# First full kernel for group norm, per-head attention and a ConvNeXt block on a [2, 128, 32, 32] input, with hand-placed semaphores on all five engines

A Trainium2 kernel in raw Bass, reviewed for correctness before it was run.

## The reference

~~~python
import numpy as np
import jax
import jax.numpy as jnp
def _softmax(x, axis=-1):
    return jax.nn.softmax(x, axis=axis)
def _gelu(x):
    return jax.nn.gelu(x, approximate=True)
def _silu(x):
    return jax.nn.silu(x)
def _sigmoid(x):
    return jax.nn.sigmoid(x)
def _layernorm(x, axis=-1, eps=1e-05):
    m = jnp.mean(x, axis=axis, keepdims=True)
    v = jnp.var(x, axis=axis, keepdims=True)
    return (x - m) / jnp.sqrt(v + eps)
def _scatter_add(tgt, idx, src, axis=0):
    return tgt.at[idx].add(src)
def _segment_sum(src, seg, n):
    return jax.ops.segment_sum(src, seg, n)
kernel_name = 'mk_conv_preact_d2_conv_nchw256_r2_3f93f1'
def setup_inputs(seed: int=0):
    np.random.seed(seed)
    _w = jnp.asarray
    def _rec_inputs():
        import jax
        import jax.numpy as jnp
        _gk = jax.random.key(seed)
        x = -0.0005207 + 1.001 * jax.random.normal(jax.random.fold_in(_gk, 1), (2, 128, 32, 32), jnp.float32)
        return x
    x = _rec_inputs()
    def _L0_conv_setup():
        import jax, jax.numpy as jnp
        import numpy as np
        CHANNELS = 128
        HEADS = 8
        HEAD_DIM = CHANNELS // HEADS
        SCALE = HEAD_DIM ** (-0.5)
        key = jax.random.key(seed)
        ks = jax.random.split(key, 9)
        x = jax.random.normal(ks[0], (2, CHANNELS, 32, 32), dtype=jnp.float32)
        def w(k):
            bound = 1.0 / np.sqrt(HEAD_DIM)
            return jax.random.uniform(k, (HEADS, HEAD_DIM, HEAD_DIM), dtype=jnp.float32, minval=-bound, maxval=bound)
        def b(k):
            bound = 1.0 / np.sqrt(HEAD_DIM)
            return jax.random.uniform(k, (HEADS, HEAD_DIM), dtype=jnp.float32, minval=-bound, maxval=bound)
        return {'x': x, 'Wq': w(ks[1]), 'bq': b(ks[2]), 'Wk': w(ks[3]), 'bk': b(ks[4]), 'Wv': w(ks[5]), 'bv': b(ks[6]), 'Wp': w(ks[7]), 'bp': b(ks[8])}
    _L0_conv_all = _L0_conv_setup()
    _L0_conv_in = {k: v for k, v in _L0_conv_all.items() if k in ('Wq', 'bq', 'Wk', 'bk', 'Wv', 'bv', 'Wp', 'bp')}
    del _L0_conv_all
    def _L1_conv_setup():
        import jax, jax.numpy as jnp
        import numpy as np
        from jax import lax
        B, DIM, H, W = (32, 128, 56, 56)
        HID = 4 * DIM
        EPS = 1e-06
        key = jax.random.key(seed)
        ks = jax.random.split(key, 8)
        x = jax.random.normal(ks[0], (B, DIM, H, W), dtype=jnp.float32)
        conv_w = jax.random.normal(ks[1], (DIM, 1, 7, 7), dtype=jnp.float32) * 0.05
        conv_b = jax.random.normal(ks[2], (DIM,), dtype=jnp.float32) * 0.01
        ln_g = jnp.ones((DIM,), dtype=jnp.float32)
        ln_b = jnp.zeros((DIM,), dtype=jnp.float32)
        w1 = jax.random.normal(ks[3], (DIM, HID), dtype=jnp.float32) * (1.0 / np.sqrt(DIM))
        b1 = jax.random.normal(ks[4], (HID,), dtype=jnp.float32) * 0.01
        w2 = jax.random.normal(ks[5], (HID, DIM), dtype=jnp.float32) * (1.0 / np.sqrt(HID))
        b2 = jax.random.normal(ks[6], (DIM,), dtype=jnp.float32) * 0.01
        return {'x': x, 'conv_w': conv_w, 'conv_b': conv_b, 'ln_g': ln_g, 'ln_b': ln_b, 'w1': w1, 'b1': b1, 'w2': w2, 'b2': b2}
    _L1_conv_all = _L1_conv_setup()
    _L1_conv_in = {k: v for k, v in _L1_conv_all.items() if k in ('conv_w', 'conv_b', 'ln_g', 'ln_b', 'w1', 'b1', 'w2', 'b2')}
    del _L1_conv_all
    return {'x': x, 'L0_conv_Wq': _L0_conv_in['Wq'], 'L0_conv_bq': _L0_conv_in['bq'], 'L0_conv_Wk': _L0_conv_in['Wk'], 'L0_conv_bk': _L0_conv_in['bk'], 'L0_conv_Wv': _L0_conv_in['Wv'], 'L0_conv_bv': _L0_conv_in['bv'], 'L0_conv_Wp': _L0_conv_in['Wp'], 'L0_conv_bp': _L0_conv_in['bp'], 'L1_conv_conv_w': _L1_conv_in['conv_w'], 'L1_conv_conv_b': _L1_conv_in['conv_b'], 'L1_conv_ln_g': _L1_conv_in['ln_g'], 'L1_conv_ln_b': _L1_conv_in['ln_b'], 'L1_conv_w1': _L1_conv_in['w1'], 'L1_conv_b1': _L1_conv_in['b1'], 'L1_conv_w2': _L1_conv_in['w2'], 'L1_conv_b2': _L1_conv_in['b2']}
def reference(x, L0_conv_Wq, L0_conv_bq, L0_conv_Wk, L0_conv_bk, L0_conv_Wv, L0_conv_bv, L0_conv_Wp, L0_conv_bp, L1_conv_conv_w, L1_conv_conv_b, L1_conv_ln_g, L1_conv_ln_b, L1_conv_w1, L1_conv_b1, L1_conv_w2, L1_conv_b2):
    import jax
    import jax.numpy as jnp
    def _L0_conv_ref(x, Wq, bq, Wk, bk, Wv, bv, Wp, bp):
        import jax, jax.numpy as jnp
        import numpy as np
        CHANNELS = 128
        HEADS = 8
        HEAD_DIM = CHANNELS // HEADS
        SCALE = HEAD_DIM ** (-0.5)
        b_, c, h, w = x.shape
        n = h * w
        xh = x.reshape(b_, HEADS, HEAD_DIM, n)
        proj = lambda W, bias, t: jnp.einsum('god,bgdn->bgon', W, t) + bias[None, :, :, None]
        q = proj(Wq, bq, xh)
        k = proj(Wk, bk, xh)
        v = proj(Wv, bv, xh)
        attn = jnp.einsum('bgdi,bgdj->bgij', q, k) * SCALE
        attn = jax.nn.softmax(attn, axis=-1)
        out = jnp.einsum('bgij,bgdj->bgdi', attn, v)
        out = proj(Wp, bp, out)
        return out.reshape(b_, c, h, w)
    def _L1_conv_ref(x, conv_w, conv_b, ln_g, ln_b, w1, b1, w2, b2):
        import jax, jax.numpy as jnp
        import numpy as np
        from jax import lax
        B, DIM, H, W = (32, 128, 56, 56)
        HID = 4 * DIM
        EPS = 1e-06
        dim = x.shape[1]
        y = lax.conv_general_dilated(x, conv_w, window_strides=(1, 1), padding=((3, 3), (3, 3)), dimension_numbers=('NCHW', 'OIHW', 'NCHW'), feature_group_count=dim)
        y = y + conv_b[None, :, None, None]
        y = jnp.transpose(y, (0, 2, 3, 1))
        mu = jnp.mean(y, axis=-1, keepdims=True)
        var = jnp.mean(jnp.square(y - mu), axis=-1, keepdims=True)
        y = (y - mu) * lax.rsqrt(var + EPS) * ln_g + ln_b
        h = jax.nn.gelu(jnp.einsum('bhwc,cf->bhwf', y, w1) + b1, approximate=False)
        y = jnp.einsum('bhwf,fc->bhwc', h, w2) + b2
        return jnp.transpose(y, (0, 3, 1, 2))
    def _gn(v, G=32, eps=1e-05):
        B_, C_, H_, W_ = v.shape
        g = v.reshape(B_, G, C_ // G, H_, W_)
        m = jnp.mean(g, axis=(2, 3, 4), keepdims=True)
        s = jnp.var(g, axis=(2, 3, 4), keepdims=True)
        return ((g - m) / jnp.sqrt(s + eps)).reshape(v.shape)
    def _ln_c(v, eps=1e-06):
        m = jnp.mean(v, axis=1, keepdims=True)
        s = jnp.var(v, axis=1, keepdims=True)
        return (v - m) / jnp.sqrt(s + eps)
    def _ln_t(v, eps=1e-05):
        m = jnp.mean(v, axis=-1, keepdims=True)
        s = jnp.var(v, axis=-1, keepdims=True)
        return (v - m) / jnp.sqrt(s + eps)
    def _to_tokens(v):
        B_, C_, H_, W_ = v.shape
        return v.reshape(B_, C_, H_ * W_).transpose(0, 2, 1)
    def _from_tokens(t, like):
        B_, C_, H_, W_ = like.shape
        return t.transpose(0, 2, 1).reshape(B_, C_, H_, W_)
    x = x + _L0_conv_ref(_gn(x), L0_conv_Wq, L0_conv_bq, L0_conv_Wk, L0_conv_bk, L0_conv_Wv, L0_conv_bv, L0_conv_Wp, L0_conv_bp)
    x = x + _L1_conv_ref(_gn(x), L1_conv_conv_w, L1_conv_conv_b, L1_conv_ln_g, L1_conv_ln_b, L1_conv_w1, L1_conv_b1, L1_conv_w2, L1_conv_b2)
    return x
_drawn_inputs = setup_inputs
def setup_inputs(seed=0):
    import zlib
    import numpy as np
    out = dict(_drawn_inputs(seed))
    spreads = {'L1_conv_ln_g': (1.0, 0.2), 'L1_conv_ln_b': (0.0, 0.1)}
    factors = {'L0_conv_bq': 8.0,
     'L0_conv_bk': 8.0,
     'L1_conv_conv_b': 3.369,
     'L1_conv_b1': 8.0,
     'L1_conv_b2': 6.578}
    for name, (base, spread) in spreads.items():
        noise = np.random.default_rng([zlib.crc32(name.encode()), seed]).standard_normal(out[name].shape)
        drawn = base * np.exp(spread * noise) if base else spread * noise
        out[name] = jnp.asarray(drawn.astype(out[name].dtype))
    for name, factor in factors.items():
        out[name] = (out[name] * factor).astype(out[name].dtype)
    return out
~~~

## The kernel

A first version; none has passed the check yet.

The kernel computes both residual layers in one launch. Attention runs as 16 (batch, head) trips. Q and K are split into three bf16 parts stacked on 96 rows, and the negated row maximum enters as three further contraction rows, so the transposed scores arrive already shifted for `Exp`. Score maxima run two heads ahead, and the transposes and normalisation of one head overlap the next. The second layer does the 7x7 depthwise convolution as matmuls over shifted copies, takes the LayerNorm statistics on TensorE, and runs the MLP with large buffers reused by aliasing.

~~~python
from contextlib import ExitStack
import concourse.bass as bass
from concourse import mybir
F32 = mybir.dt.float32
BF16 = mybir.dt.bfloat16
ACT = mybir.ActivationFunctionType
ALU = mybir.AluOpType
AX = mybir.AxisListType
P = 128
B = 2
HEADS, D = 8, 16
SIDE = 32
N = SIDE * SIDE
T = B * HEADS
NT = N // P
HALF = N // 2
PARTS = 3
STACK = 6 * D
ROWS = STACK + PARTS
Q_ORDER = (0, 1, 2, 0, 1, 0)
K_ORDER = (0, 0, 0, 1, 1, 2)
SCALE = float(D) ** -0.5
VW = 32
PR = 4
KS = 7
PAD = KS // 2
WIDE = SIDE + 2 * PAD
PADDED = WIDE * WIDE
SHIFTS = 4
CG = P // SHIFTS
GROUPS = P // CG
SPAN = 2
TAPS = GROUPS * KS * SPAN
HID = 4 * P
FC = HID // P
GN_EPS = 1e-5
LN_EPS = 1e-6
(C_WQ, C_WK, C_WV, C_WP, C_ID, C_CENTRE, C_GROUP, C_MEAN, C_ONES, C_MASK) = range(0, 10 * P, P)
C_TAPS = C_MASK + CG
C_COLS = C_TAPS + TAPS
(V_BQ, V_BK, V_BP, V_CB, V_G, V_B, V_B2, V_B1) = range(C_COLS, C_COLS + 8)
C_END = V_B1 + FC
MIDDLE = T // 4 + 1
OT_AT = 128
def build(nc, x, wpack, bvrow, ones3, w1, w2, out):
    parts_dram = nc.dram_tensor("parts_dram", (2, B, PARTS, HEADS, D, N), BF16, kind="Internal").ap()
    with ExitStack() as ctx:
        def sb(name, shape, dt=F32):
            return ctx.enter_context(nc.sbuf_tensor(name, shape, dt))
        def sem(name):
            return ctx.enter_context(nc.semaphore(name))
        xs = sb("xs", [P, B, N])
        xn = sb("xn", [P, B, N])
        w = sb("w", [P, C_END])
        bv = sb("bv", [1, P])
        rest = sb("rest", [P, 2, N])
        part = sb("part", [P, 2, PARTS, N], BF16)
        qs = sb("qs", [P, T * N], BF16)
        ks = sb("ks", [P, T * N], BF16)
        va = sb("va", [P, T * NT * VW])
        vh = sb("vh", [P, 2, NT, VW])
        pr = sb("pr", [P, PR, N])
        mx = sb("mx", [P, 2, NT])
        mres = sb("mres", [P, 2, NT])
        mlast = sb("mlast", [P, 2, NT])
        mparts = sb("mparts", [P, 2, PARTS * NT], BF16)
        mrows = sb("mrows", [PARTS * NT, 2, P], BF16)
        idb = sb("idb", [P, P], BF16)
        u = sb("u", [P, 2, 2 * P])
        rden = sb("rden", [P, 2, 4, 2])
        ot = sb("ot", [P, NT, T * D])
        oc = sb("oc", [P, B, N])
        x1 = xs
        xpad = sb("xpad", [P, PADDED + SHIFTS])
        xr = sb("xr", [P, GROUPS, PADDED + SHIFTS])
        wt = sb("wt", [P, TAPS, CG])
        gn_tiles = {k: [sb(f"{k}_{n}", [P, m]) for n, m in (("stats", 12), ("chan", 2), ("dev", 1), ("spread", 1), ("vareps", 1), ("rstd", 1))]
                    for k in ("in0", "in1", "mid0", "mid1")}
        vareps = sb("vareps", [P, B, NT])
        rstd = sb("rstd", [P, B, NT])
        power = sb("power", [P, NT])
        b1s = sb("b1s", [P, FC])
        w1s = sb("w1s", [P, HID])
        w1g = sb("w1g", [P, HID])
        w2s = sb("w2s", [P, FC, P])
        ps = ctx.enter_context(nc.psum_tensor("ps", [P, 8, HALF], F32))
        sm = [ps[:, 2 * i:2 * i + 2, :].rearrange("p a n -> p (a n)") for i in range(2)]
        st = [ps[:, 4 + i, :] for i in range(2)]
        pv = ps[:, 6, :]
        mi = ps[:, 7, :]
        mt = mi[0:PARTS * NT, 0:P // 2].bitcast(BF16)
        otp = mi[:, OT_AT:OT_AT + 2 * P].rearrange("p (k q v) -> p q k v", q=4, v=VW)
        y = [rest[:, b, :] for b in range(B)]
        whole = part[:, :, :, :].rearrange("p i n c -> p (i n c)").bitcast(F32)
        yc = [whole[:, b * N:(b + 1) * N] for b in range(B)]
        sq = y
        yn = xn
        diag = whole[:, B * N:(B + 1) * N]
        hid = pr
        fin = [oc[:, b, :] for b in range(B)]
        lower = ps[:, 4:6, :].rearrange("p a n -> p (a n)")
        conv_out = [sm[0], lower]
        scale_out = [sm[0], lower]
        mlp_out = lower
        ident = w[:, C_ID:C_ID + P]
        centre = w[:, C_CENTRE:C_CENTRE + P]
        group = w[:, C_GROUP:C_GROUP + P]
        ones = w[:, C_ONES:C_ONES + P]
        spreadm = ones
        def vec(c, n=1):
            return w[:, c:c + n]
        made = {}
        def S(name, b=None):
            full = name if b is None else f"{name}_{b}"
            if full not in made:
                made[full] = sem(full)
            return made[full]
        s_ready = sem("s_ready")
        max_done = sem("max_done")
        m_step = sem("m_step")
        mt_ready = sem("mt_ready")
        mt_done = sem("mt_done")
        s_mrow = [sem(f"s_mrow{r}") for r in range(2)]
        st_ready = sem("st_ready")
        exp_done = sem("exp_done")
        pv_done = sem("pv_done")
        vh_ready = sem("vh_ready")
        u_ready = sem("u_ready")
        ot_ready = sem("ot_ready")
        rd_ready = sem("rd_ready")
        ot_done = sem("ot_done")
        block = ctx.enter_context(nc.Block())
        def later(t, n):
            return not isinstance(t, int) or t >= n
        def gn_dve(v, k, col, source, arrived, dest, done):
            stats, chan, dev, spread, ve, rs = gn_tiles[k]
            v.wait_ge(*arrived)
            for c in range(2):
                nc.vector.bn_stats(stats[:, 6 * c:6 * c + 6],
                                   source[:, c * HALF:(c + 1) * HALF]).then_inc(S(k + "_stats"), 1)
            v.wait_ge(S(k + "_stats"), 2)
            nc.vector.bn_aggr(chan[:, :], stats[:, :]).then_inc(S(k + "_chan"), 1)
            v.wait_ge(S(k + "_mean"), 1)
            v.wait_ge(S(k + "_chan"), 1)
            nc.vector.tensor_tensor(dev[:, :], chan[:, 0:1], mi[:, col:col + 1], ALU.subtract).then_inc(S(k + "_dev"), 1)
            v.wait_ge(S(k + "_dev"), 1)
            nc.vector.scalar_tensor_tensor(out=spread[:, :], in0=dev[:, :], scalar=dev[:, 0:1], in1=chan[:, 1:2],
                                           op0=ALU.mult, op1=ALU.add).then_inc(S(k + "_spread"), 1)
            v.wait_ge(S(k + "_var"), 1)
            nc.vector.tensor_scalar(ve[:, :], mi[:, col + 1:col + 2], GN_EPS, None, ALU.add).then_inc(S(k + "_ve"), 1)
            v.wait_ge(S(k + "_rstd"), 1)
            if len(dest.shape) == 3:
                source = source.rearrange("p (a c) -> p a c", c=SIDE)
            nc.vector.tensor_scalar(dest, source, mi[:, col:col + 1], rs[:, 0:1],
                                    ALU.subtract, ALU.mult).then_inc(done, 1)
        def gn_pe(t, k, col):
            _, chan, _, spread, _, _ = gn_tiles[k]
            t.wait_ge(S(k + "_chan"), 1)
            nc.tensor.matmul(mi[:, col:col + 1], group, chan[:, 0:1], start=True, stop=True).then_inc(S(k + "_mean"), 1)
            t.wait_ge(S(k + "_spread"), 1)
            nc.tensor.matmul(mi[:, col + 1:col + 2], group, spread[:, :], start=True, stop=True)\
                .then_inc(S(k + "_var"), 1)
        def gn_pool(g, k):
            ve, rs = gn_tiles[k][4:]
            g.wait_ge(S(k + "_ve"), 1)
            nc.gpsimd.tensor_tensor(rs[:, :], ve[:, :], power[:, 0:1], ALU.pow).then_inc(S(k + "_rstd"), 1)
        @block.sync
        def _(sp):
            sp.dma_start(xs[:, 0, :], x[0]).then_inc(S("x", 0), 16)
            sp.dma_start(w[:, :], wpack).then_inc(S("w"), 16)
            sp.dma_start(xs[:, 1, :], x[1]).then_inc(S("x", 1), 16)
            sp.dma_start(bv[:, :], bvrow).then_inc(S("bv"), 16)
            sp.dma_start(ks[STACK:ROWS, :], ones3).then_inc(S("kones"), 16)
            for b in range(B):
                for i in range(2):
                    for n in range(PARTS):
                        sp.wait_ge(S(f"part{i}{n}", b), 1)
                        sp.dma_start(parts_dram[i, b, n].rearrange("h d n -> (h d) n"),
                                     part[:, i, n, :]).then_inc(S("parts", b), 16)
                sp.wait_ge(S("parts", b), 2 * PARTS * 16)
                for order, dst, i in ((Q_ORDER, qs, 0), (K_ORDER, ks, 1)):
                    for g, n in enumerate(order):
                        sp.dma_start(
                            dst[g * D:(g + 1) * D, b * HEADS * N:(b + 1) * HEADS * N]
                            .rearrange("d (h n) -> d h n", n=N),
                            parts_dram[i, b, n].rearrange("h d n -> d h n")).then_inc(S("stack", b), 16)
            sp.dma_start(w1s[:, :], w1).then_inc(S("w12"), 16)
            sp.dma_start(w2s[:, :, :], w2.rearrange("(f p) c -> p f c", p=P)).then_inc(S("w12"), 16)
            def row_max(s, r):
                sp.wait_ge(mt_done, s + 1)
                sp.dma_start(qs[STACK:ROWS, bass.ds(s * N, N)].rearrange("r (i p) -> r i p", p=P),
                             mrows[:, r, :]).then_inc(s_mrow[r], 16)
            row_max(0, 0)
            row_max(1, 1)
            with sp.Fori(1, T // 2) as pair:
                row_max(2 * pair, 0)
                row_max(2 * pair + 1, 1)
            for b in range(B):
                sp.wait_ge(S("xpad", b), 1)
                if b:
                    sp.wait_ge(S("conv", b - 1), 1)
                for g in range(GROUPS):
                    for s in range(SHIFTS):
                        sp.dma_start(xr[s * CG:(s + 1) * CG, g, 0:PADDED],
                                     xpad[g * CG:(g + 1) * CG, s:s + PADDED]).then_inc(S("rep", b), 16)
            for b in range(B):
                sp.wait_ge(S("fin", b), 1)
                sp.dma_start(out[b], fin[b]).then_inc(S("out"), 16)
            sp.wait_ge(S("out"), 16 * B)
        @block.gpsimd
        def _(g):
            nc.gpsimd.memset(power[:, :], -0.5).then_inc(S("power"), 1)
            nc.gpsimd.memset(va[:, :], 0.0).then_inc(S("va0"), 1)
            g.wait_ge(S("va0"), 1)
            nc.gpsimd.memset(va[:, :].rearrange("p (t v) -> p t v", v=VW)[:, :, D:D + 1], 1.0).then_inc(S("va0"), 1)
            g.wait_ge(S("power"), 1)
            g.wait_ge(S("w"), 16)
            nc.gpsimd.tensor_copy(idb[:, :], ident).then_inc(S("idb"), 1)
            for b in range(B):
                gn_pool(g, f"in{b}")
                for i in range(2):
                    g.wait_ge(S(f"rest{i}", b), 1)
                    nc.gpsimd.tensor_copy(part[:, i, 1, :], rest[:, i, :]).then_inc(S(f"part{i}1", b), 1)
            nc.gpsimd.memset(xpad[:, :], 0.0).then_inc(S("xpad0"), 1)
            nc.gpsimd.tensor_tensor(
                wt[:, :, :], w[:, C_TAPS:C_COLS].rearrange("p (m a) -> p m a", a=1).broadcast_to([P, TAPS, CG]),
                w[:, C_MASK:C_MASK + CG].rearrange("p (a c) -> p a c", a=1).broadcast_to([P, TAPS, CG]),
                ALU.mult).then_inc(S("wt"), 1)
            def split_max(s, r):
                g.wait_ge(max_done, NT * s + NT)
                if later(s, 2):
                    g.wait_ge(mt_ready, s - 1)
                hi, mid, lo = (mparts[:, r, n * NT:(n + 1) * NT] for n in range(PARTS))
                nc.gpsimd.tensor_scalar(hi, mx[:, r, :], -1.0, 0.0, ALU.mult, ALU.add).then_inc(m_step, 1)
                g.wait_ge(m_step, 5 * s + 1)
                nc.gpsimd.tensor_tensor(mres[:, r, :], mx[:, r, :], hi, ALU.add).then_inc(m_step, 1)
                g.wait_ge(m_step, 5 * s + 2)
                nc.gpsimd.tensor_scalar(mid, mres[:, r, :], -1.0, 0.0, ALU.mult, ALU.add).then_inc(m_step, 1)
                g.wait_ge(m_step, 5 * s + 3)
                nc.gpsimd.tensor_tensor(mlast[:, r, :], mres[:, r, :], mid, ALU.add).then_inc(m_step, 1)
                g.wait_ge(m_step, 5 * s + 4)
                nc.gpsimd.tensor_scalar(lo, mlast[:, r, :], -1.0, 0.0, ALU.mult, ALU.add).then_inc(m_step, 1)
            def fetch_v(t, r):
                if later(t, 2):
                    g.wait_ge(pv_done, NT * t - NT)
                nc.gpsimd.tensor_copy(vh[:, r, :, :].rearrange("p j v -> p (j v)"),
                                      va[:, bass.ds(t * (NT * VW), NT * VW)]).then_inc(vh_ready, 1)
            split_max(0, 0)
            for b in range(B):
                g.wait_ge(S("va", b), 1)
            g.wait_ge(S("va0"), 2)
            fetch_v(0, 0)
            split_max(1, 1)
            fetch_v(1, 1)
            with g.Fori(1, T // 2) as pair:
                split_max(2 * pair, 0)
                fetch_v(2 * pair, 0)
                split_max(2 * pair + 1, 1)
                fetch_v(2 * pair + 1, 1)
            for b in range(B):
                gn_pool(g, f"mid{b}")
            for b in range(B):
                g.wait_ge(S("ln_ve", b), 1)
                nc.gpsimd.tensor_tensor(rstd[:, b, :], vareps[:, b, :], power[:, :], ALU.pow).then_inc(S("ln_rstd", b), 1)
        @block.scalar
        def _(a):
            a.wait_ge(S("w"), 16)
            a.wait_ge(S("va0"), 2)
            for b in range(B):
                for i in range(2):
                    a.wait_ge(S(f"proj{i}", b), 1)
                    if b:
                        a.wait_ge(S("parts", b - 1), 2 * PARTS * 16)
                    nc.scalar.activation(part[:, i, 0, :], sm[i], ACT.Identity, bias=vec(V_BQ + i)).then_inc(S(f"part{i}0", b), 1)
                a.wait_ge(S("projv", b), 1)
                for c in range(2):
                    for j in range(4):
                        last = nc.scalar.activation(
                            va[:, :].rearrange("p (t j v) -> p j t v", j=NT, v=VW)
                            [:, 4 * c + j, b * HEADS:(b + 1) * HEADS, 0:D],
                            st[c][:, j * P:(j + 1) * P].rearrange("p (h d) -> p h d", d=D), ACT.Copy)
                last.then_inc(S("va", b), 1)
            def copy_max(s, r):
                a.wait_ge(mt_ready, s + 1)
                if later(s, 2):
                    a.wait_ge(s_mrow[r], (s - r) * 8)
                nc.scalar.activation(mrows[:, r, :], mt, ACT.Copy).then_inc(mt_done, 1)
            def copy_u(t, r):
                a.wait_ge(pv_done, NT * t + NT)
                if later(t, 2):
                    a.wait_ge(ot_ready, t - 1)
                nc.scalar.activation(u[:, r, :], pv[:, 0:2 * P], ACT.Copy).then_inc(u_ready, 1)
            def head(t, r, last=False):
                for j in range(NT):
                    for c in range(2):
                        a.wait_ge(st_ready, 2 * NT * t + (2 * j + c + 1))
                        if c == 0 and not (isinstance(t, int) and NT * t + j < PR):
                            a.wait_ge(pv_done, NT * t + (j - PR + 1))
                        nc.scalar.activation(pr[:, j % PR, c * HALF:(c + 1) * HALF], st[c], ACT.Exp,
                                             scale=SCALE).then_inc(exp_done, 1)
                    if j == 0 and later(t, 1):
                        copy_u(t - 1, 1 - r)
                    if j == 4 and not last:
                        copy_max(t + 1, 1 - r)
            def finish(b):
                a.wait_ge(S("ot_T", b), 1)
                nc.scalar.activation(oc[:, b, :], sm[0], ACT.Copy).then_inc(S("oc", b), 1)
            copy_max(0, 0)
            head(0, 0)
            head(1, 1)
            with a.Fori(1, MIDDLE) as pair:
                head(2 * pair, 0)
                head(2 * pair + 1, 1)
            finish(0)
            with a.Fori(MIDDLE, T // 2 - 1) as pair:
                head(2 * pair, 0)
                head(2 * pair + 1, 1)
            head(T - 2, 0)
            head(T - 1, 1, last=True)
            copy_u(T - 1, 1)
            finish(1)
            for b in range(B):
                a.wait_ge(S("conv", b), 1)
                nc.scalar.activation(y[b], conv_out[b], ACT.Identity, bias=vec(V_CB)).then_inc(S("y", b), 1)
                a.wait_ge(S("centred", b), 1)
                nc.scalar.activation(sq[b], sm[1], ACT.Square).then_inc(S("sq", b), 1)
                nc.scalar.activation(yc[b], sm[1], ACT.Copy).then_inc(S("yc", b), 1)
            for b in range(B):
                for f in range(FC):
                    a.wait_ge(S(f"hid{f}", b), 1)
                    if b:
                        a.wait_ge(S("mlp", 0), 1)
                    a.wait_ge(S("b1"), 1)
                    nc.scalar.activation(hid[:, f, :], sm[f % 2], ACT.Gelu, bias=b1s[:, f:f + 1]).then_inc(S(f"gelu{f}", b), 1)
        @block.vector
        def _(v):
            def split(b):
                for i in range(2):
                    v.wait_ge(S(f"proj{i}", b), 1)
                    if b:
                        v.wait_ge(S(f"part{i}1", b - 1), 1)
                    v.wait_ge(S(f"part{i}0", b), 1)
                    nc.vector.scalar_tensor_tensor(out=rest[:, i, :], in0=sm[i], scalar=vec(V_BQ + i),
                                                   in1=part[:, i, 0, :], op0=ALU.add, op1=ALU.subtract)\
                        .then_inc(S(f"rest{i}", b), 1)
                for i in range(2):
                    v.wait_ge(S(f"part{i}1", b), 1)
                    v.wait_ge(S(f"rest{i}", b), 1)
                    nc.vector.tensor_tensor(part[:, i, 2, :], rest[:, i, :], part[:, i, 1, :], ALU.subtract)\
                        .then_inc(S(f"part{i}2", b), 1)
            v.wait_ge(S("w"), 16)
            for b in range(B):
                gn_dve(v, f"in{b}", 2 * b, xs[:, b, :], (S("x", b), 16), xn[:, b, :], S("xn", b))
                split(b)
            def maxima(s, r, i):
                v.wait_ge(s_ready, NT * s + (i + 1))
                if i == 0 and later(s, 2):
                    v.wait_ge(m_step, 5 * s - 5)
                nc.vector.tensor_reduce(mx[:, r, i:i + 1], sm[i % 2], AX.X, ALU.max).then_inc(max_done, 1)
            def normalise(t, r):
                v.wait_ge(ot_ready, t + 1)
                nc.vector.reciprocal(rden[:, r, :, :], otp[:, :, :, D]).then_inc(rd_ready, 1)
                v.wait_ge(rd_ready, t + 1)
                nc.vector.tensor_tensor(
                    ot[:, :, bass.ds(t * D, D)].rearrange("p (q k) d -> p q k d", k=2),
                    otp[:, :, :, 0:D],
                    rden[:, r, :, :].rearrange("p q (k a) -> p q k a", a=1).broadcast_to([P, 4, 2, D]), ALU.mult).then_inc(ot_done, 1)
            def head(t, r, ahead=True):
                for i in range(NT):
                    if ahead:
                        maxima(t + 2, r, i)
                    if i == 2 and later(t, 1):
                        normalise(t - 1, 1 - r)
            def finish(b):
                v.wait_ge(S("projp", b), 1)
                nc.vector.scalar_tensor_tensor(out=x1[:, b, :], in0=sm[1], scalar=vec(V_BP), in1=xs[:, b, :],
                                               op0=ALU.add, op1=ALU.add).then_inc(S("x1", b), 1)
            def norm_mid(b):
                if b:
                    v.wait_ge(S("rep", b - 1), 16 * GROUPS * SHIFTS)
                v.wait_ge(S("xpad0"), 1)
                inner = xpad[:, 0:PADDED].rearrange("p (a c) -> p a c", c=WIDE)[:, PAD:PAD + SIDE, PAD:PAD + SIDE]
                gn_dve(v, f"mid{b}", 4 + 2 * b, x1[:, b, :], (S("x1", b), 1), inner, S("xpad", b))
            for i in range(NT):
                maxima(0, 0, i)
            for i in range(NT):
                maxima(1, 1, i)
            head(0, 0)
            head(1, 1)
            with v.Fori(1, MIDDLE) as pair:
                head(2 * pair, 0)
                head(2 * pair + 1, 1)
            finish(0)
            with v.Fori(MIDDLE, T // 2 - 1) as pair:
                head(2 * pair, 0)
                head(2 * pair + 1, 1)
            head(T - 2, 0, ahead=False)
            head(T - 1, 1, ahead=False)
            normalise(T - 1, 1)
            norm_mid(0)
            v.wait_ge(S("w12"), 32)
            nc.vector.tensor_scalar(w1g[:, :], w1s[:, :], vec(V_G), None, ALU.mult).then_inc(S("w1g"), 1)
            v.wait_ge(S("lnb"), 1)
            nc.vector.tensor_tensor(b1s[:, :], mi[:, 16:16 + FC], vec(V_B1, FC), ALU.add).then_inc(S("b1"), 1)
            finish(1)
            norm_mid(1)
            for b in range(B):
                v.wait_ge(S("ln_var", b), 1)
                nc.vector.tensor_scalar(vareps[:, b, :], mi[:, 32 + NT * b:32 + NT * b + NT], LN_EPS, None, ALU.add)\
                    .then_inc(S("ln_ve", b), 1)
                v.wait_ge(S("ln_rstd", b), 1)
                if b:
                    v.wait_ge(S("scale", b - 1), 1)
                nc.vector.tensor_tensor(
                    diag.rearrange("p (i c) -> p i c", c=P),
                    ident.rearrange("p (a c) -> p a c", a=1).broadcast_to([P, NT, P]),
                    rstd[:, b, :].rearrange("p (i a) -> p i a", a=1).broadcast_to([P, NT, P]), ALU.mult).then_inc(S("diag", b), 1)
                v.wait_ge(S("scale", b), 1)
                v.wait_ge(S("yc", b), 1)
                nc.vector.tensor_tensor(yn[:, b, :], yc[b], scale_out[b], ALU.mult).then_inc(S("yn", b), 1)
            for b in range(B):
                v.wait_ge(S("mlp", b), 1)
                nc.vector.scalar_tensor_tensor(out=fin[b], in0=mlp_out, scalar=vec(V_B2), in1=x1[:, b, :],
                                               op0=ALU.add, op1=ALU.add).then_inc(S("fin", b), 1)
        @block.tensor
        def _(t_):
            def project(b):
                t_.wait_ge(S("xn", b), 1)
                if b:
                    for i in range(2):
                        t_.wait_ge(S(f"part{i}0", b - 1), 1)
                        t_.wait_ge(S(f"rest{i}", b - 1), 1)
                    t_.wait_ge(S("va", b - 1), 1)
                for i in range(2):
                    for c in range(2):
                        last = nc.tensor.matmul(sm[i][:, c * HALF:(c + 1) * HALF], vec(C_WQ + i * P, P),
                                                xn[:, b, c * HALF:(c + 1) * HALF], start=True, stop=True)
                    last.then_inc(S(f"proj{i}", b), 1)
                t_.wait_ge(S("bv"), 16)
                for j in range(NT):
                    o = st[j // 4][:, (j % 4) * P:(j % 4 + 1) * P]
                    nc.tensor.matmul(o, xn[:, b, j * P:(j + 1) * P], vec(C_WV, P), start=True, stop=False)
                    last = nc.tensor.matmul(o, ones[0:1, :], bv[:, :], start=False, stop=True)
                last.then_inc(S("projv", b), 1)
            t_.wait_ge(S("w"), 16)
            for b in range(B):
                gn_pe(t_, f"in{b}", 2 * b)
                project(b)
            def scores(s, i):
                if not (isinstance(s, int) and NT * s + i < 2):
                    t_.wait_ge(max_done, NT * s + (i - 1))
                for c in range(2):
                    last = nc.tensor.matmul(sm[i % 2][:, c * HALF:(c + 1) * HALF],
                                            qs[0:STACK, bass.ds(s * N + i * P, P)],
                                            ks[0:STACK, bass.ds(s * N + c * HALF, HALF)], start=True, stop=True)
                last.then_inc(s_ready, 1)
            def turn_max(s, r):
                t_.wait_ge(m_step, 5 * s + 5)
                if later(s, 1):
                    t_.wait_ge(mt_done, s)
                if later(s, 3):
                    t_.wait_ge(ot_done, s - 2)
                nc.tensor.transpose(mt, mparts[:, r, :], idb[:, :]).then_inc(mt_ready, 1)
            def turn_u(t, r):
                t_.wait_ge(u_ready, t + 1)
                t_.wait_ge(mt_done, t + 1)
                if later(t, 1):
                    t_.wait_ge(ot_done, t)
                for i in range(2):
                    last = nc.tensor.transpose(mi[:, OT_AT + i * P:OT_AT + (i + 1) * P],
                                               u[:, r, i * P:(i + 1) * P], ident)
                last.then_inc(ot_ready, 1)
            def scores_t(t, j):
                for c in range(2):
                    if not (isinstance(t, int) and 2 * NT * t + 2 * j + c < 2):
                        t_.wait_ge(exp_done, 2 * NT * t + (2 * j + c - 1))
                    nc.tensor.matmul(st[c], ks[0:ROWS, bass.ds(t * N + j * P, P)],
                                     qs[0:ROWS, bass.ds(t * N + c * HALF, HALF)],
                                     start=True, stop=True).then_inc(st_ready, 1)
            def times_v(t, r, j):
                if j == 0:
                    t_.wait_ge(vh_ready, t + 1)
                    if later(t, 1):
                        t_.wait_ge(u_ready, t)
                t_.wait_ge(exp_done, 2 * NT * t + (2 * j + 2))
                for q in range(4):
                    last = nc.tensor.matmul(pv[q * VW:(q + 1) * VW, 0:2 * P], vh[:, r, j, :],
                                            pr[:, j % PR, 2 * P * q:2 * P * (q + 1)],
                                            start=(j == 0), stop=(j == NT - 1))
                last.then_inc(pv_done, 1)
            def head(t, r, ahead=True, last=False):
                for j in range(NT):
                    if j == 0:
                        t_.wait_ge(s_mrow[r], (t - r) * 8 + 16)
                    scores_t(t, j)
                    if j:
                        times_v(t, r, j - 1)
                    if j == 1 and later(t, 1):
                        turn_u(t - 1, 1 - r)
                    if j == 3 and not last:
                        turn_max(t + 1, 1 - r)
                    if ahead:
                        scores(t + 2, j)
                times_v(t, r, NT - 1)
            def finish(b):
                t_.wait_ge(ot_done, HEADS * (b + 1))
                t_.wait_ge(max_done, NT * T if b else NT * (2 * MIDDLE + 2))
                for i in range(NT):
                    last = nc.tensor.transpose(
                        sm[0][:, i * P:(i + 1) * P],
                        ot[:, i, b * P:(b + 1) * P], ident)
                last.then_inc(S("ot_T", b), 1)
                t_.wait_ge(S("oc", b), 1)
                for c in range(2):
                    last = nc.tensor.matmul(sm[1][:, c * HALF:(c + 1) * HALF], vec(C_WP, P),
                                            oc[:, b, c * HALF:(c + 1) * HALF], start=True, stop=True)
                last.then_inc(S("projp", b), 1)
            for i in range(2):
                t_.wait_ge(S(f"rest{i}", 1), 1)
                t_.wait_ge(S(f"part{i}0", 1), 1)
            t_.wait_ge(S("stack", 0), 16 * 12)
            t_.wait_ge(S("idb"), 1)
            for i in range(NT):
                scores(0, i)
            for i in range(NT):
                scores(1, i)
            turn_max(0, 0)
            t_.wait_ge(S("kones"), 16)
            t_.wait_ge(S("va", 1), 1)
            head(0, 0)
            head(1, 1)
            with t_.Fori(1, 3) as pair:
                head(2 * pair, 0)
                head(2 * pair + 1, 1)
            t_.wait_ge(S("stack", 1), 16 * 12)
            with t_.Fori(3, MIDDLE) as pair:
                head(2 * pair, 0)
                head(2 * pair + 1, 1)
            finish(0)
            t_.wait_ge(S("x1", 0), 1)
            with t_.Fori(MIDDLE, T // 2 - 1) as pair:
                head(2 * pair, 0)
                head(2 * pair + 1, 1)
            head(T - 2, 0, ahead=False)
            head(T - 1, 1, ahead=False, last=True)
            turn_u(T - 1, 1)
            def conv(b, half):
                for m in range(KS * SPAN):
                    dy, e = m // SPAN, m % SPAN
                    at = (dy + half * SIDE // 2) * WIDE + e * SHIFTS
                    for g in range(GROUPS):
                        rows = xr[:, g, at:at + SIDE // 2 * WIDE].rearrange("p (a c) -> p a c", c=WIDE)
                        last = nc.tensor.matmul(conv_out[b][g * CG:(g + 1) * CG, half * HALF:(half + 1) * HALF],
                                                wt[:, g * KS * SPAN + m, :], rows[:, :, 0:SIDE],
                                                start=(m == 0), stop=(m == KS * SPAN - 1))
                if half:
                    last.then_inc(S("conv", b), 1)
            def centre_out(b):
                t_.wait_ge(S("y", b), 1)
                if b:
                    t_.wait_ge(S("yc", b - 1), 1)
                for c in range(2):
                    last = nc.tensor.matmul(sm[1][:, c * HALF:(c + 1) * HALF], centre, y[b][:, c * HALF:(c + 1) * HALF],
                                            start=True, stop=True)
                last.then_inc(S("centred", b), 1)
            def ln_var(b):
                t_.wait_ge(S("sq", b), 1)
                for i in range(NT):
                    last = nc.tensor.matmul(mi[:, 32 + NT * b + i:32 + NT * b + i + 1], sq[b][:, i * P:(i + 1) * P],
                                            vec(C_MEAN), start=True, stop=True)
                last.then_inc(S("ln_var", b), 1)
            def ln_scale(b):
                t_.wait_ge(S("diag", b), 1)
                for c in range(2):
                    last = nc.tensor.matmul(scale_out[b][:, c * HALF:(c + 1) * HALF], spreadm,
                                            diag[:, c * HALF:(c + 1) * HALF], start=True, stop=True)
                last.then_inc(S("scale", b), 1)
            def mlp(b, f):
                if f == 0:
                    t_.wait_ge(S("yn", b), 1)
                    t_.wait_ge(S("w1g"), 1)
                if b or f >= 2:
                    t_.wait_ge(S(f"gelu{(f - 2) % FC}", b if f >= 2 else b - 1), 1)
                elif f == 1:
                    t_.wait_ge(S("yc", 1), 1)
                for c in range(2):
                    last = nc.tensor.matmul(sm[f % 2][:, c * HALF:(c + 1) * HALF], w1g[:, f * P:(f + 1) * P],
                                            yn[:, b, c * HALF:(c + 1) * HALF], start=True, stop=True)
                last.then_inc(S(f"hid{f}", b), 1)
            def mlp_down(b, f):
                t_.wait_ge(S(f"gelu{f}", b), 1)
                if f == 0:
                    t_.wait_ge(S("fin", 0) if b else S("yn", 1), 1)
                for c in range(2):
                    last = nc.tensor.matmul(mlp_out[:, c * HALF:(c + 1) * HALF], w2s[:, f, :],
                                            hid[:, f, c * HALF:(c + 1) * HALF], start=(f == 0), stop=(f == FC - 1),
                                            skip_group_check=True)
                if f == FC - 1:
                    last.then_inc(S("mlp", b), 1)
            gn_pe(t_, "mid0", 4)
            t_.wait_ge(S("w12"), 32)
            for f in range(FC):
                last = nc.tensor.matmul(mi[:, 16 + f:17 + f], w1s[:, f * P:(f + 1) * P], vec(V_B), start=True, stop=True)
            last.then_inc(S("lnb"), 1)
            finish(1)
            t_.wait_ge(S("wt"), 1)
            t_.wait_ge(S("rep", 0), 16 * GROUPS * SHIFTS)
            conv(0, 0)
            gn_pe(t_, "mid1", 6)
            conv(0, 1)
            centre_out(0)
            ln_var(0)
            t_.wait_ge(S("rep", 1), 16 * GROUPS * SHIFTS)
            conv(1, 0)
            ln_scale(0)
            conv(1, 1)
            centre_out(1)
            mlp(0, 0)
            ln_var(1)
            mlp(0, 1)
            mlp(0, 2)
            ln_scale(1)
            mlp(0, 3)
            for f in range(FC):
                mlp_down(0, f)
            mlp(1, 0)
            mlp(1, 1)
            for f in range(2, FC):
                mlp(1, f)
                mlp_down(1, f - 2)
            for f in range(2, FC):
                mlp_down(1, f)
    return nc
def kernel(**inputs):
    import numpy as np
    import concourse.bacc as bacc
    from concourse.bass_utils import run_bass_kernel_spmd
    def get(name):
        return np.ascontiguousarray(inputs[name])
    def heads_on_diagonal(m):
        full = np.zeros((P, P), m.dtype)
        for h in range(HEADS):
            full[h * D:(h + 1) * D, h * D:(h + 1) * D] = m[h].T
        return full
    f32 = np.float32
    eye = np.eye(P, dtype=f32)
    centre = (eye - np.full((P, P), 1.0 / P, f32)).astype(f32)
    in_group = np.kron(np.eye(P // 4, dtype=f32), np.full((4, 4), 0.25, f32))
    mask = np.tile(np.eye(CG, dtype=f32), (SHIFTS, 1))
    conv_w = get("L1_conv_conv_w").reshape(P, KS, KS)
    taps = np.zeros((SHIFTS, CG, GROUPS, KS, SPAN), conv_w.dtype)
    for s in range(SHIFTS):
        for e in range(SPAN):
            if e * SHIFTS + s < KS:
                taps[s, :, :, :, e] = conv_w[:, :, e * SHIFTS + s].reshape(GROUPS, CG, KS).transpose(1, 0, 2)
    columns = [get(n).reshape(P, 1) for n in ("L0_conv_bq", "L0_conv_bk", "L0_conv_bp", "L1_conv_conv_b",
                                              "L1_conv_ln_g", "L1_conv_ln_b", "L1_conv_b2")]
    wpack = np.concatenate(
        [heads_on_diagonal(get(f"L0_conv_W{n}")) for n in "qkvp"]
        + [eye, centre, in_group, np.full((P, P), 1.0 / P, f32), np.ones((P, P), f32), mask,
           taps.reshape(P, TAPS)]
        + columns + [get("L1_conv_b1").reshape(FC, P).T], axis=1)
    arrays = {
        "x": get("x").reshape(B, P, N),
        "wpack": np.ascontiguousarray(wpack),
        "bvrow": get("L0_conv_bv").reshape(1, P),
        "ones3": np.ones((PARTS, T * N), mybir.dt.np(BF16)),
        "w1": get("L1_conv_w1"),
        "w2": get("L1_conv_w2"),
    }
    nc = bacc.Bacc("TRN2", target_bir_lowering=False, num_devices=1)
    args = [nc.dram_tensor(n, a.shape, mybir.dt.from_np(a.dtype), kind="ExternalInput").ap()
            for n, a in arrays.items()]
    out = nc.dram_tensor("out", (B, P, N), F32, kind="ExternalOutput").ap()
    build(nc, *args, out)
    r = run_bass_kernel_spmd(nc, [arrays], core_ids=[0])
    return r.results[0]["out"].reshape(B, P, SIDE, SIDE)
~~~

## The check

The check is the build for the chip, then a run in the instruction-level simulator with its race detector on. The run must end, and the outputs must be finite and agree with the reference within bounds. The ways it can end:

A. it passes
B. a data race: two accesses to the same memory (SBUF, PSUM or DRAM) that nothing orders, a PSUM bank conflict among them
C. a semaphore race: a wait that different increments can meet, or an increment or clear that is not ordered with a wait and can change what the wait sees
D. deadlock or hang: instructions wait on each other for ever, whether the build finds the cycle, the simulator stops, or the run times out
E. NaN or inf turns up in an output or on the way
F. wrong values: finite, but they differ from the reference by more than the check allows
G. a read of memory that was never written or still holds another tile's data, or an access out of bounds
H. the build refuses the kernel: no space, an operand or instruction that the hardware rules do not allow, or a check of the builder such as low-precision accumulation
I. the chip stops the program with an error

## The review, before the run

**PSUM bank 7 (`mi`) deserves the least trust.** It holds the group-norm columns 0–7, the `lnb` columns 16–19, the LayerNorm columns 32–47, `mt` at 0–63 (partitions 0–23) and `otp` at 128–383. TensorE writes all of these. ScalarE reads `mt`; VectorE reads the rest. The Trainium skill's PSUM page says accesses must be kept apart per bank and 32-partition quadrant, even at disjoint addresses.

- In head t, TensorE runs `turn_u(t-1)` at j=1 and `turn_max(t+1)` at j=3. VectorE runs `normalise(t-1)` at i=2, which raises `ot_done` to t.
- With s=t+1, `t_.wait_ge(ot_done, s - 2)` asks only for t-1. `turn_u(t-1)` has already waited for that value, so the line adds nothing. Excluding `normalise(t-1)` needs s-1.
- No other edge helps. Before j=3, `scores(t+2, 2)` has waited only for `maxima(t+2, 0)`, and `normalise` follows `maxima(t+2, 2)`. `m_step` and `mt_done` do not cover it either. The first case is `turn_max(2)` against `normalise(0)`.
- `copy_max(t+1)` on ScalarE is unordered with the same VectorE reads.
- After `gn_pe(t_, "mid0", 4)`, TensorE waits only for `w12`, which arrived long before, and writes `mi[:, 16 + f:17 + f]`. At that time VectorE reads `mi[:, 5]` for `ve`, then `mi[:, 4:5]` as a scalar. These are likely to overlap in time as well as being unordered.
- `ln_var(0)` writes columns 32–39 with no wait on the `mid1` normalisation that reads column 6.

The byte ranges in these pairs are disjoint, so an address-only detector would accept them.

**Other PSUM banks are safe.**
- `sm`: `scores(s,i)` waits for `max_done` 8s+i-1, which is `maxima(s,i-2)`. `finish(0)` waits for 96 = 12 heads × 8.
- `st`: exp_done 16t+2j+c-1 is the exp of (j-1,c).
- `pv`: `copy_u` waits for 8t+8, and the next `times_v` waits for `u_ready`. The four groups lie in different quadrants.
- `lower`: `y_1`, `yn_1` and `fin_0` order the convolution, scale and MLP uses.

**SBUF reuse is safe.**
- `pr` slots wait for `pv_done` 8t+j-3. `vh` waits for 8t-8, `u` for `ot_ready` t-1, `mparts` for `mt_ready` s-1, and `mx` for `m_step` 5s-5.
- `mrows` waits for `s_mrow[r]` at 8(s-r), with one DMA in flight per semaphore.
- `part` for b=1 waits for `parts_0` ≥ 96. `xpad` waits for `rep_0` = 256, and `xr` waits for `conv_0`.
- `yc`, `diag`, `y`, `hid`, `fin` and `x1` alias buffers whose readers are ordered through earlier chains.

**Counts and deadlock.** Shared DMA semaphores are waited at their full sums: 96, 192, 32, 256. `stack_1` is waited before trip 3, where `scores(8)` begins. ScalarE's `copy_max` at j=4 needs `turn_max` at j=3, which needs `split_max(t+1)`, whose maxima came from the previous head. No cycle was found.

**Bounds and initialisation.** The last convolution slice ends at 840+608 = 1448, the row length. The highest element read is 1441, inside the 1444 written. The ones column and zero padding of `va` are written before use. SBUF totals about 205,000 bytes per partition, under 208 KiB.

**Layout and numerics.** Query q·256+k·128+p maps to block 2q+k in `ot`, as written. The Q/K orders keep the six leading products. The mask, tap, group, centre and rstd-broadcast matrices are consistent, and both epsilons match. `Gelu` matches the exact form.

**Smaller doubt.** `row_max` copies a [24, 128] source into a [3, 8, 128] destination, so the builder must accept unequal shapes of equal size.

A 31%, B 50%, C 2%, D 3%, E 1%, F 4%, G 2%, H 6%, I 1%.

Forecast: B.

## The result

The version failed with a data race.

~~~text
PsumBankConflict: PSUM bank conflict (core 0): DVE READ(ps) and the earlier PE WRITE(ps) both use PSUM bank 7, partitions 0-31, and nothing orders them: the earlier instruction is PE instruction #171 and engine DVE is only synchronized with PE instructions through #164. Two engines may not access one 2048-byte PSUM bank within the same 32-partition quadrant at the same time, reads included and whether or not their bytes overlap (here partitions 0-23 on PE and 0-127 on DVE): the bank is one single-ported RAM per partition and the hardware does not arbitrate. On trn2 the NEFF runs to completion and NRT reports TRAINIUM_NC_ERROR_TYPE_PSUM_COLLISION (NRT_EXEC_COMPLETED_WITH_ERR, code 1004), a colliding read can return corrupted data and a colliding Activation or DVE write is mostly dropped; measured for every pairing of a PE write, an Activation read or write and a DVE read or write in one block, clean across quadrants and across banks. Order the two with a semaphore wait, or put them on different banks. (neuron-cc's scheduler fences such pairs, in a pass concourse does not run; Tile serializes the accesses to each PSUM bank.)
Prior Instruction I-1705 :  PE Matmult wait:S[mt_done]>=2 out=[dt.bfloat16@ps_set+7168:[[8192, 24], [1, 128]]] in=[dt.bfloat16@idb_set:[[128, 128], [1, 128]], dt.bfloat16@mparts_set:[[48, 128], [1, 24]]] start_tensor_calc=True stop_tensor_calc=True is_transpose=True tile_size=(128, 32) tile_position=(0, 0)  update:S[mt_ready]++1
Current Instruction I-1128 : DVE Reciprocal wait:S[ot_ready]>=1 out=[dt.float32@rden_set:[[16, 128], [1, 8]]] in=[dt.float32@ps_set+3728:[[4096, 128], [32, 4], [128, 2]]]  update:S[rd_ready]++1
~~~

## The repair

A later version passed the same check. Against the failing version:

~~~diff
--- before.py
+++ after.py
@@ -78,6 +78,7 @@
                     for k in ("in0", "in1", "mid0", "mid1")}
         vareps = sb("vareps", [P, B, NT])
         rstd = sb("rstd", [P, B, NT])
+        zeros = sb("zeros", [P, NT])
         power = sb("power", [P, NT])
         b1s = sb("b1s", [P, FC])
         w1s = sb("w1s", [P, HID])
@@ -210,10 +211,11 @@
         @block.gpsimd
         def _(g):
             nc.gpsimd.memset(power[:, :], -0.5).then_inc(S("power"), 1)
+            nc.gpsimd.memset(zeros[:, :], 0.0).then_inc(S("power"), 1)
             nc.gpsimd.memset(va[:, :], 0.0).then_inc(S("va0"), 1)
             g.wait_ge(S("va0"), 1)
             nc.gpsimd.memset(va[:, :].rearrange("p (t v) -> p t v", v=VW)[:, :, D:D + 1], 1.0).then_inc(S("va0"), 1)
-            g.wait_ge(S("power"), 1)
+            g.wait_ge(S("power"), 2)
             g.wait_ge(S("w"), 16)
             nc.gpsimd.tensor_copy(idb[:, :], ident).then_inc(S("idb"), 1)
             for b in range(B):
@@ -227,22 +229,21 @@
                 w[:, C_MASK:C_MASK + CG].rearrange("p (a c) -> p a c", a=1).broadcast_to([P, TAPS, CG]),
                 ALU.mult).then_inc(S("wt"), 1)
             def split_max(s, r):
+                if later(s, 2):
+                    g.wait_ge(pv_done, NT * s - NT)
+                    g.wait_ge(mt_ready, s - 1)
                 g.wait_ge(max_done, NT * s + NT)
-                if later(s, 2):
-                    g.wait_ge(mt_ready, s - 1)
                 hi, mid, lo = (mparts[:, r, n * NT:(n + 1) * NT] for n in range(PARTS))
-                nc.gpsimd.tensor_scalar(hi, mx[:, r, :], -1.0, 0.0, ALU.mult, ALU.add).then_inc(m_step, 1)
+                nc.gpsimd.tensor_tensor(hi, zeros[:, :], mx[:, r, :], ALU.subtract).then_inc(m_step, 1)
                 g.wait_ge(m_step, 5 * s + 1)
                 nc.gpsimd.tensor_tensor(mres[:, r, :], mx[:, r, :], hi, ALU.add).then_inc(m_step, 1)
                 g.wait_ge(m_step, 5 * s + 2)
-                nc.gpsimd.tensor_scalar(mid, mres[:, r, :], -1.0, 0.0, ALU.mult, ALU.add).then_inc(m_step, 1)
+                nc.gpsimd.tensor_tensor(mid, zeros[:, :], mres[:, r, :], ALU.subtract).then_inc(m_step, 1)
                 g.wait_ge(m_step, 5 * s + 3)
                 nc.gpsimd.tensor_tensor(mlast[:, r, :], mres[:, r, :], mid, ALU.add).then_inc(m_step, 1)
                 g.wait_ge(m_step, 5 * s + 4)
-                nc.gpsimd.tensor_scalar(lo, mlast[:, r, :], -1.0, 0.0, ALU.mult, ALU.add).then_inc(m_step, 1)
+                nc.gpsimd.tensor_tensor(lo, zeros[:, :], mlast[:, r, :], ALU.subtract).then_inc(m_step, 1)
             def fetch_v(t, r):
-                if later(t, 2):
-                    g.wait_ge(pv_done, NT * t - NT)
                 nc.gpsimd.tensor_copy(vh[:, r, :, :].rearrange("p j v -> p (j v)"),
                                       va[:, bass.ds(t * (NT * VW), NT * VW)]).then_inc(vh_ready, 1)
             split_max(0, 0)
@@ -401,12 +402,12 @@
             v.wait_ge(S("w12"), 32)
             nc.vector.tensor_scalar(w1g[:, :], w1s[:, :], vec(V_G), None, ALU.mult).then_inc(S("w1g"), 1)
             v.wait_ge(S("lnb"), 1)
-            nc.vector.tensor_tensor(b1s[:, :], mi[:, 16:16 + FC], vec(V_B1, FC), ALU.add).then_inc(S("b1"), 1)
+            nc.vector.tensor_tensor(b1s[:, :], pv[:, 0:FC], vec(V_B1, FC), ALU.add).then_inc(S("b1"), 1)
             finish(1)
             norm_mid(1)
             for b in range(B):
                 v.wait_ge(S("ln_var", b), 1)
-                nc.vector.tensor_scalar(vareps[:, b, :], mi[:, 32 + NT * b:32 + NT * b + NT], LN_EPS, None, ALU.add)\
+                nc.vector.tensor_scalar(vareps[:, b, :], pv[:, 32 + NT * b:32 + NT * b + NT], LN_EPS, None, ALU.add)\
                     .then_inc(S("ln_ve", b), 1)
                 v.wait_ge(S("ln_rstd", b), 1)
                 if b:
@@ -458,12 +459,12 @@
                 t_.wait_ge(m_step, 5 * s + 5)
                 if later(s, 1):
                     t_.wait_ge(mt_done, s)
-                if later(s, 3):
-                    t_.wait_ge(ot_done, s - 2)
+                if later(s, 2):
+                    t_.wait_ge(ot_done, s - 1)
                 nc.tensor.transpose(mt, mparts[:, r, :], idb[:, :]).then_inc(mt_ready, 1)
             def turn_u(t, r):
                 t_.wait_ge(u_ready, t + 1)
-                t_.wait_ge(mt_done, t + 1)
+                t_.wait_ge(mt_done, T if isinstance(t, int) and t == T - 1 else t + 2)
                 if later(t, 1):
                     t_.wait_ge(ot_done, t)
                 for i in range(2):
@@ -565,8 +566,9 @@
                 last.then_inc(S("centred", b), 1)
             def ln_var(b):
                 t_.wait_ge(S("sq", b), 1)
+                t_.wait_ge(S("ln_ve", b - 1) if b else S("b1"), 1)
                 for i in range(NT):
-                    last = nc.tensor.matmul(mi[:, 32 + NT * b + i:32 + NT * b + i + 1], sq[b][:, i * P:(i + 1) * P],
+                    last = nc.tensor.matmul(pv[:, 32 + NT * b + i:32 + NT * b + i + 1], sq[b][:, i * P:(i + 1) * P],
                                             vec(C_MEAN), start=True, stop=True)
                 last.then_inc(S("ln_var", b), 1)
             def ln_scale(b):
@@ -599,8 +601,9 @@
                     last.then_inc(S("mlp", b), 1)
             gn_pe(t_, "mid0", 4)
             t_.wait_ge(S("w12"), 32)
+            t_.wait_ge(u_ready, T)
             for f in range(FC):
-                last = nc.tensor.matmul(mi[:, 16 + f:17 + f], w1s[:, f * P:(f + 1) * P], vec(V_B), start=True, stop=True)
+                last = nc.tensor.matmul(pv[:, f:f + 1], w1s[:, f * P:(f + 1) * P], vec(V_B), start=True, stop=True)
             last.then_inc(S("lnb"), 1)
             finish(1)
             t_.wait_ge(S("wt"), 1)
~~~

## Which parts matter

Each of these was run through the same check:

- the repair without its part at lines 238 to 245 (from `nc.gpsimd.tensor_scalar(mid, mres[:, r, :], -1.0, 0.0, ALU.mult, ALU.a`) of the failing version: passed the check
- the repair without its part at lines 216 to 234 (from `g.wait_ge(S("power"), 1)`) of the failing version: failed with a data race ("RaceCondition: Single-core race (core 0) / WRITE(vh) without proper synchronization with prior op READ(vh) which is PE instruction #142, but this WRITE is only synchronized with PE instructions through #138. / Prior Instruction I-1650 :  PE Matmult out=[dt.float32@ps_set+396288:[[4096, 32], [1, 256]]] in=[dt.float32@pr_set+3840:[[4096, 128], [1, 256]], dt.float32@vh_set+224:[[512, 128], [1, 32]]] start_tensor_calc=False stop_tensor_calc=True tile_size=(128, 32) tile_position=(0, 96)  update:S[pv_done]++1")
- the repair without its part at lines 404 to 409 (from `nc.vector.tensor_tensor(b1s[:, :], mi[:, 16:16 + FC], vec(V_B1, FC), A`) of the failing version: read memory that it had not written, or went out of bounds ("RuntimeError: Attempt to read data for psum tensor ps (id: 1) accessed memory that's partially uninitialized")
- only the part of the repair at lines 81 to 213 (from `power = sb("power", [P, NT])`) of the failing version: failed with a data race, as before
- only the part of the repair at lines 404 to 409 (from `nc.vector.tensor_tensor(b1s[:, :], mi[:, 16:16 + FC], vec(V_B1, FC), A`) of the failing version: failed with a data race, as before
- only the part of the repair at lines 461 to 466 (from `if later(s, 3):`) of the failing version: failed with a data race, as before

## Why

**The fault.** PSUM bank 7 (`mi`) serves two short pipelines at once. TensorE writes the transposed maxima to `mt` at its start, on partitions 0-23. VectorE reads the transposed attention output `otp` from column 128 of the same bank. The bytes are disjoint, but quadrant 0 is shared.

The printed operands identify the pair.
- `ps_set+7168` in bf16 is fp32 element 3584 = 7·512. The wait `mt_done>=2` and row 0 of `mparts` make it `turn_max(2, 0)`, issued in TensorE's `head(1, 1)` at j=3.
- `ps_set+3728` is 3584 + 128 + 16, the denominators in `otp[:, :, :, D]`. The wait `ot_ready>=1` makes it `normalise(0, 0)`.

The numbers count out. VectorE runs `normalise(0)` after `maxima(3, 1, 2)`, which waits for `s_ready` 27, the last matmul of `scores(3, 2)`. If that is #164, `scores_t(1, 3)` is #165-166, `times_v(1, 1, 2)` is #167-170, and `turn_max(2)` is #171.

Nothing orders the reverse direction. `scores(3, 2)` waited for `max_done` 25, that is `maxima(3, 0)`. The only relevant wait is:

`if later(s, 3):` / `t_.wait_ge(ot_done, s - 2)`

For s=2 it emits nothing. For larger s it asks for t-1 (s=t+1), which `turn_u(t-1)` has already waited for. `normalise(t-1)` raises `ot_done` to t.

**What removes it.** `if later(s, 2):` with `t_.wait_ge(ot_done, s - 1)` makes `turn_max(t+1)` wait for `normalise(t-1)`. This is a real ordering. It also orders `copy_max(t+1)`, which follows `turn_max(t+1)`. There is no cycle: of TensorE's head t, `normalise(t-1)` needs `turn_u(t-1)` at j=1 and, where maxima run ahead, scores up to j=2. Both precede j=3.

The run with only lines 461-466 still fails with a data race, whose text is not printed. The code offers other bank-7 pairs. After `gn_pe(t_, "mid0", 4)` the `lnb` matmuls write columns 16-19 while VectorE may read columns 4 and 5. `ln_var(0)` is not ordered after the `mid1` normalisation, which reads column 6. The repair moves both results to `pv` in bank 6, and the last `copy_u` is already ordered before them, since `turn_u(T - 1, 1)` waited for `u_ready` at T. That separates the banks, so these pairs no longer share one.

**What the partial runs mean.**
- Without lines 404-409 the run reads uninitialised PSUM, because the writes moved to `pv` while the reads stayed in `mi`. Writers and readers have to move together.
- Without lines 216-234 it reports a `vh` race. The other part has deleted `fetch_v`'s `pv_done` wait, and the replacement in `split_max` is missing. This is no sign of a `vh` race in the failing version.
- Without lines 238-245 it passes, so changing `mid` and `lo` to `tensor_tensor` and deleting the wait in `fetch_v` are unnecessary.

By the code, the `zeros` tile, the `hi` form and the relocated `pv_done` wait also do not touch bank 7. No run isolates the `hi` form or the relocated `pv_done` wait.

Four added waits look implied already. `t_.wait_ge(u_ready, T)` repeats the wait of `turn_u(T - 1, 1)`. The new `mt_done` count in `turn_u` follows from `u_ready`, since `copy_max(t+1)` precedes `copy_u(t)` on ScalarE. The `b1` wait follows from `mid1_chan`, and the `ln_ve` wait from `diag_0`. Dropping them is not run.

**Not settled.** No run drops only lines 461-466, or only the later TensorE lines, from the repair. By the code, a smaller repair would be the two `turn_max` lines plus the move of `lnb` and `ln_var` with its readers: not run.

## On a chip

It can do harm. The Trainium skill's PSUM page reports that a TensorE write and a VectorE read of one bank and quadrant at the same time raise `PSUM_COLLISION` (status 1004), even at disjoint columns, and that colliding reads mostly return wrong data; here that could spoil the softmax denominators or outputs. Whether these instructions actually overlap in time on a chip is not shown.

## The review in hindsight

The review was right, and it named the exact pair: "The first case is `turn_max(2)` against `normalise(0)`." The deciding step was comparing the wait's count with what TensorE already held: `ot_done` at s-2 is t-1, which `turn_u(t-1)` had waited for, while `normalise(t-1)` raises it to t. It then closed the side routes through `max_done`, `m_step` and `mt_done`, and it named s-1, the count the repair uses.

It also listed the `lnb` and `ln_var(0)` writes beside the mid group-norm reads. The repair moves both to another bank, and the run with only the `turn_max` and `turn_u` lines still fails with a data race, which agrees with that list.

Two small flaws remain. For s=2 the guard `if later(s, 3):` emits no wait at all, so in the first case the line is absent rather than redundant; the count s-1 alone, with the guard left at 3, would have left the reported pair open. The remark "an address-only detector would accept them" seems to lie behind the 31% for a pass, although ending B in the check's own list names a PSUM bank conflict. The doubt about `row_max` shapes is closed, since the repair passes with those lines unchanged.

## What to carry to other kernels

List every engine's accesses to each PSUM bank by 32-partition quadrant, not by byte range, and find what orders each pair of accesses by different engines, two reads included. When a wait guards a bank in a software pipeline, compare its count with what the same engine has already waited for; a count that adds nothing may be one trip short. Check the first trips separately, since a guard such as `later(s, 3)` can remove the wait where it is first needed. When a result moves to another bank, or a wait to another function, move its readers and the matching wait together.
